# A change to a kernel

A Trainium2 kernel in Tile. Each change is traced through the code before it is run; then its result is given, and at the end why.

## The inputs

From the reference program:

~~~python
kernel_name = 'mk_adj_seq_d1_adj_256_870abe'
def setup_inputs(seed: int = 0):
    np.random.seed(seed)
    _w = jnp.asarray
    def _rec_inputs():
        import jax
        import jax.numpy as jnp
        _gk = jax.random.key(seed)
        x = -9.806e-05 + 1 * jax.random.normal(jax.random.fold_in(_gk, 1), (16, 1024, 256), jnp.float32)
        _a = jax.random.bernoulli(jax.random.fold_in(_gk, 2), 0.00390625, (1024, 1024))
        _a = jnp.logical_or(_a, jnp.swapaxes(_a, -1, -2))
        _a = jnp.logical_or(_a, jnp.eye(1024, dtype=bool))
        _af = _a.astype(jnp.float32)
        _af = _af * jax.random.uniform(jax.random.fold_in(_gk, 3), (1024, 1024), jnp.float32, 0.05, 0.189921)
        adj = _af
        return x, adj
    x, adj = _rec_inputs()
    def _L0_gnn_setup():
        import jax, jax.numpy as jnp
        import numpy as np
        B, C, D = (16, 128, 256)
        key = jax.random.key(seed)
        ks = jax.random.split(key, 12)
        s = 0.05
        return {'h_t': jax.random.normal(ks[0], (B, C, D), jnp.float32), 'A_a': jax.random.normal(ks[1], (C, C), jnp.float32) * s, 'A_m': jax.random.normal(ks[2], (C, C), jnp.float32) * s, 'W1': jax.random.normal(ks[3], (2 * D, D), jnp.float32) * s, 'b1': jax.random.normal(ks[4], (D,), jnp.float32) * s, 'W2': jax.random.normal(ks[5], (D, 1), jnp.float32) * s, 'b2': jax.random.normal(ks[6], (1,), jnp.float32) * s, 'Wa': jax.random.normal(ks[7], (D, D), jnp.float32) * s, 'ba': jax.random.normal(ks[8], (D,), jnp.float32) * s, 'Wm': jax.random.normal(ks[9], (D, D), jnp.float32) * s, 'bm': jax.random.normal(ks[10], (D,), jnp.float32) * s, 'beta1': jnp.float32(1.0), 'beta2': jnp.float32(1.0), 'beta3': jnp.float32(1.0)}
    _L0_gnn_all = _L0_gnn_setup()
    _L0_gnn_in = {k: v for k, v in _L0_gnn_all.items() if k in ('W1', 'b1', 'W2', 'b2', 'Wa', 'ba', 'Wm', 'bm', 'beta1', 'beta2', 'beta3', )}
    del _L0_gnn_all
    return {
        "x": x,
        "adj": adj,
        "L0_gnn_W1": _L0_gnn_in["W1"],
        "L0_gnn_b1": _L0_gnn_in["b1"],
        "L0_gnn_W2": _L0_gnn_in["W2"],
        "L0_gnn_b2": _L0_gnn_in["b2"],
        "L0_gnn_Wa": _L0_gnn_in["Wa"],
        "L0_gnn_ba": _L0_gnn_in["ba"],
        "L0_gnn_Wm": _L0_gnn_in["Wm"],
        "L0_gnn_bm": _L0_gnn_in["bm"],
        "L0_gnn_beta1": _L0_gnn_in["beta1"],
        "L0_gnn_beta2": _L0_gnn_in["beta2"],
        "L0_gnn_beta3": _L0_gnn_in["beta3"],
    }
~~~

## The kernel

This version passes the check below.

~~~python
from contextlib import ExitStack
import concourse.bass as bass
import concourse.tile as tile
from concourse import bass_isa, mybir
from concourse._compat import with_exitstack
from concourse.masks import make_identity
FP = mybir.dt.float32
FR = mybir.dt.float32r
I32 = mybir.dt.int32
AF = mybir.ActivationFunctionType
ALU = mybir.AluOpType
AX = mybir.AxisListType
P = 128
@with_exitstack
def kernel_body(
    ctx: ExitStack,
    tc: tile.TileContext,
    x: bass.AP,
    xT: bass.AP,
    adj: bass.AP,
    adjT: bass.AP,
    W1: bass.AP,
    b1: bass.AP,
    W2: bass.AP,
    b2: bass.AP,
    Wa: bass.AP,
    ba: bass.AP,
    Wm: bass.AP,
    bm: bass.AP,
    beta1: bass.AP,
    beta2: bass.AP,
    beta3: bass.AP,
    out: bass.AP,
):
    nc = tc.nc
    B, N, D = x.shape
    NT = N // P
    DC = D // P
    GB = 4
    NG = B // GB
    GD = GB * D
    W = 64
    NW = P // W
    TW = 5
    E = TW * P
    S = 24
    RC = 5 + S
    BIG = float(N * N)
    assert D == 256 and DC == 2 and NW == 2 and S % 8 == 0
    const = ctx.enter_context(tc.tile_pool(name="const", bufs=1))
    dram = ctx.enter_context(tc.tile_pool(name="dram", bufs=1, space=bass.MemoryType.DRAM))
    table = [dram.tile([N, 2 * GD], FP, name=f"table{g}") for g in range(NG)]
    who = [dram.tile([P, E], FP, name=f"who{w}") for w in range(NT * NW)]
    adj_flat = adjT.rearrange("v (u one) -> (v u) one", one=1)
    x_rows = x.rearrange("b n d -> n b d")
    xT_rows = xT.rearrange("b (c p) n -> p (b c) n", p=P)
    def load_rows(src, n, name):
        t = const.tile([P, n], FP, name=name)
        nc.scalar.dma_start(t, bass.AP(tensor=src.tensor, offset=src.offset, ap=[[0, P], [1, n]]))
        return t
    def load_weights(src, name):
        t = const.tile([P, DC, D], FP, name=name)
        nc.scalar.dma_start(t, src.rearrange("(c p) k -> p c k", p=P))
        return t
    w_u = load_weights(W1[0:D], "w_u")
    w_v = load_weights(W1[D:2 * D], "w_v")
    b1_b = load_rows(b1, D, "b1_b")
    w2_b = load_rows(W2, D, "w2_b")
    b2_b = load_rows(b2, 1, "b2_b")
    def iota(shape, pattern, base, step, name):
        t = const.tile(shape, FP, name=name)
        nc.gpsimd.iota(t, pattern=pattern, base=base, channel_multiplier=step,
                       allow_small_or_imprecise_dtypes=True)
        return t
    ident = const.tile([P, P], FP, name="ident")
    make_identity(nc, ident)
    ones = const.tile([P, 2], FP, name="ones")
    nc.vector.memset(ones[:, 0:1], 1.0)
    nc.vector.memset(ones[:, 1:2], -1.0)
    ukey = const.tile([P, N], FP, name="ukey")
    nc.vector.tensor_tensor_scan(ukey, ones[:, 0:1].to_broadcast([P, N]), ones[:, 1:2].to_broadcast([P, N]),
                                 float(N + 1), ALU.mult, ALU.add)
    slot = iota([P, E], [[1, E]], 0, 0, "slot")
    slot_of = iota([P, TW], [[P, TW]], 0, 1, "slot_of")
    nth = iota([P, S], [[1, S]], 0, 0, "nth")
    place = iota([P, W], [[1, W]], 0, 0, "place")
    row = iota([P, 1], [[0, 1]], 0, 1, "row")
    row_of = iota([P, NW, 2, W], [[W, NW], [0, 2], [1, W]], 0, 0, "row_of")
    mine = const.tile([P, NW, P], FP, name="mine")
    nc.vector.tensor_scalar(mine, row_of.rearrange("p w t v -> p w (t v)"), row, None, ALU.is_equal)
    before = const.tile([P, NW, P], FP, name="before")
    nc.vector.tensor_scalar(before, row_of.rearrange("p w t v -> p w (t v)"), row, None, ALU.is_gt)
    swap = const.tile([P, P], FR, name="swap")
    far = iota([P, NW, W], [[-W, NW], [1, W]], W, 0, "far")
    nc.vector.tensor_scalar(swap, far.rearrange("p w v -> p (w v)"), row, None, ALU.is_equal)
    late = const.tile([P, 1], FP, name="late")
    nc.vector.tensor_scalar(late, row, float(W), None, ALU.is_ge)
    nc.vector.tensor_scalar(before[:, 1, :], before[:, 1, :], late, None, ALU.mult)
    ahead = const.tile([P, NW, W], FP, name="ahead")
    for w in range(NW):
        nc.vector.tensor_copy(ahead[:, w, :], before[:, w, :W])
    uidx = const.tile([P, NT * NW, TW], I32, name="uidx")
    vidx = const.tile([P, NT * NW, TW], I32, name="vidx")
    val = const.tile([P, NT * NW, TW], FP, name="val")
    onehot = const.tile([P, NT * NW, TW, W], mybir.dt.bfloat16, name="onehot")
    thr = const.tile([P, NT], FP, name="thr")
    rest = const.tile([P, NT], FP, name="rest")
    nc.gpsimd.memset(val, 0.0)
    turns = const.tile([P, NT + 1], I32, name="turns")
    main = ctx.enter_context(ExitStack())
    gat = main.enter_context(tc.tile_pool(name="gat", bufs=1))
    one = main.enter_context(tc.tile_pool(name="one", bufs=1))
    big = main.enter_context(tc.tile_pool(name="big", bufs=2))
    pvp = main.enter_context(tc.tile_pool(name="pvp", bufs=NT))
    wk = main.enter_context(tc.tile_pool(name="wk", bufs=3))
    psc = main.enter_context(tc.tile_pool(name="psc", bufs=2, space=bass.MemoryType.PSUM))
    psa = main.enter_context(tc.tile_pool(name="psa", bufs=1, space=bass.MemoryType.PSUM))
    psm = main.enter_context(tc.tile_pool(name="psm", bufs=2, space=bass.MemoryType.PSUM))
    def small(name):
        return psm.tile([P, 512], FP, name="misc")
    def aside(vt):
        return psc.tile([P, GD], FP, name="pc") if vt < EARLY else small("pl")
    def lists(vt):
        key = big.tile([P, N], FP, name="key", bufs=2)
        nc.sync.dma_start(key, adjT[vt * P:(vt + 1) * P, :])
        yield
        R = wk.tile([P, RC], FP, name="R", bufs=2)
        top = R[:, 5:5 + S]
        count = wk.tile([P, 1], FP, name="count", bufs=2)
        unread = one.tile([P, N], mybir.dt.bfloat16, name="unread")
        nc.vector.scalar_tensor_tensor(key, key, 0.0, ukey, ALU.not_equal, ALU.mult)
        nc.scalar.activation(unread, key, AF.Sign, accum_out=count)
        for s in range(0, S, 8):
            yield
            nc.vector.max(top[:, s:s + 8], key)
            if s + 8 < S:
                nc.vector.scalar_tensor_tensor(key, key, top[:, s + 7:s + 8], key, ALU.is_lt, ALU.mult)
        used = wk.tile([P, S], FP, name="used", bufs=2)
        nc.vector.tensor_scalar(used, top, 0.0, None, ALU.is_gt, ALU.add, accum_out=R[:, 0:1])
        nc.vector.memset(R[:, 1:2], 0.0)
        nc.vector.tensor_scalar(R[:, 2:3], row, float(N), float(vt * P * N), ALU.mult, ALU.add)
        nc.vector.memset(R[:, 3:4], 1.0)
        nc.vector.scalar_tensor_tensor(R[:, 4:5], late, -float(W), row, ALU.mult, ALU.add)
        yield
        pw = aside(vt)
        for w in range(NW):
            nc.tensor.matmul(pw[:, w * RC:(w + 1) * RC], mine[:, w, :], R, start=True, stop=True)
        for w in range(NW):
            nc.tensor.matmul(pw[:, NW * RC + w:NW * RC + w + 1], before[:, w, :], R[:, 0:1], start=True, stop=True)
        nc.tensor.matmul(pw[:, NW * RC + NW:NW * RC + NW + 1], ahead.rearrange("p w v -> p (w v)"), R[:, 0:1],
                         start=True, stop=True)
        yield
        Rw = wk.tile([P, NW * RC + NW + 1], FP, name="Rw", bufs=2)
        nc.scalar.copy(Rw, pw[:, :NW * RC + NW + 1])
        held = wk.tile([P, 1], FP, name="held", bufs=2)
        nc.vector.tensor_scalar(held, Rw[:, NW * RC + NW:], -1.0, float(E), ALU.mult, ALU.add)
        nc.vector.tensor_scalar(held, held, 0.0, R[:, 0:1], ALU.max, ALU.min)
        nc.vector.tensor_tensor(rest[:, vt:vt + 1], count, held, ALU.subtract)
        none = wk.tile([P, 1], FP, name="none", bufs=2)
        nc.vector.tensor_scalar(none, held, 0.0, float(N + 1), ALU.is_equal, ALU.mult)
        nc.vector.tensor_scalar(held, held, -1.0, None, ALU.add)
        last = wk.tile([P, 1], FP, name="last", bufs=2)
        nc.vector.scalar_tensor_tensor(used, nth, held, top, ALU.is_equal, ALU.mult, accum_out=last)
        nc.vector.tensor_tensor(thr[:, vt:vt + 1], last, none, ALU.add)
        for w in range(NW):
            i = vt * NW + w
            Rv = Rw[:, w * RC:(w + 1) * RC]
            first = Rw[:, NW * RC + w:NW * RC + w + 1]
            nc.vector.tensor_tensor(Rv[:, 0:1], Rv[:, 0:1], first, ALU.add)
            nc.vector.tensor_copy(Rv[:, 1:2], first)
            early = wk.tile([P, E], FP, name="early", bufs=1)
            nc.vector.tensor_scalar(early, slot, Rv[:, 0:1], None, ALU.is_lt)
            mark = big.tile([P, E], FR, name="made", bufs=1)
            nc.vector.scalar_tensor_tensor(mark, slot, first, early, ALU.is_ge, ALU.mult)
            yield
            nc.sync.dma_start(who[i], mark.bitcast(FP))
            pe = aside(vt)
            for j in range(TW):
                nc.tensor.matmul(pe[:, j * RC:(j + 1) * RC], mark[0:W, j * P:(j + 1) * P].bitcast(FP), Rv[0:W, :],
                                 start=True, stop=True)
            yield
            L = wk.tile([P, TW, RC], FP, name="L", bufs=2)
            nc.scalar.copy(L, pe[:, :TW * RC].rearrange("p (j r) -> p j r", r=RC))
            s_of = wk.tile([P, TW], FP, name="s_of", bufs=2)
            nc.vector.tensor_tensor(s_of, slot_of, L[:, :, 1], ALU.subtract)
            eq = wk.tile([P, TW, S], FP, name="eq", bufs=2)
            nc.vector.tensor_tensor(eq, nth.unsqueeze(1).to_broadcast([P, TW, S]),
                                    s_of.unsqueeze(2).to_broadcast([P, TW, S]), ALU.is_equal)
            nc.vector.tensor_tensor(eq, eq, L[:, :, 5:], ALU.mult)
            k_of = wk.tile([P, TW], FP, name="k_of", bufs=2)
            nc.vector.tensor_reduce(k_of, eq, AX.X, ALU.add)
            nc.vector.tensor_scalar(uidx[:, i, :], k_of, -1.0, float(N), ALU.mult, ALU.add)
            nc.vector.tensor_tensor(k_of, L[:, :, 2], k_of, ALU.subtract)
            nc.vector.scalar_tensor_tensor(k_of, L[:, :, 3], -BIG, k_of, ALU.mult, ALU.add)
            nc.vector.tensor_scalar(vidx[:, i, :], k_of, BIG + N, None, ALU.add)
            nc.vector.tensor_tensor(onehot[:, i], place.unsqueeze(1).to_broadcast([P, TW, W]),
                                    L[:, :, 4:5].to_broadcast([P, TW, W]), ALU.is_equal)
            yield
            for j in range(TW):
                nc.gpsimd.indirect_dma_start(
                    out=val[:, i, j:j + 1], out_offset=None, in_=adj_flat,
                    in_offset=bass.IndirectOffsetOnAxis(ap=vidx[:, i, j:j + 1], axis=0),
                    bounds_check=N * N - 1, oob_is_err=False)
    def count_rest():
        longest = const.tile([P, NT], FP, name="longest")
        nc.gpsimd.partition_all_reduce(longest, rest, P, bass_isa.ReduceOp.max)
        most = const.tile([P, 1], FP, name="most")
        nc.vector.tensor_reduce(most, longest, AX.X, ALU.max)
        nc.vector.tensor_copy(turns[:, :NT], longest)
        nc.vector.tensor_copy(turns[:, NT:], most)
    due = {}
    def after(step, f):
        due.setdefault(step, []).append(f)
    pv, hTs = {}, {}
    def load_hT(k):
        g, nt = divmod(k, NT)
        if g < NG:
            hTs[k] = big.tile([P, GB, DC, P], FP, name="hT")
            nc.sync.dma_start(hTs[k].rearrange("p b c n -> p (b c) n"),
                              xT_rows[:, g * GB * DC:(g + 1) * GB * DC, nt * P:(nt + 1) * P])
    def rows(k):
        g, nt = divmod(k, NT)
        step = yield
        load_hT(k + 1)
        nc.scalar.dma_start(table[g][nt * P:(nt + 1) * P, GD:].rearrange("n (b d) -> n b d", b=GB),
                            x_rows[nt * P:(nt + 1) * P, g * GB:(g + 1) * GB, :])
        hT = hTs.pop(k)
        tab = big.tile([P, GD], FP, name="tab")
        for h in range(2):
            c = slice(2 * h * D, (2 * h + 2) * D)
            for wt in (w_u, w_v):
                p = small("p")
                for bb in range(2):
                    for i in range(DC):
                        nc.tensor.matmul(p[:, bb * D:(bb + 1) * D], hT[:, 2 * h + bb, i, :], wt[:, i, :],
                                         start=(i == 0), stop=(i == DC - 1))
                if wt is w_u:
                    nc.scalar.copy(tab[:, c], p)
                    if h == 1:
                        after(step + 1, lambda: nc.sync.dma_start(table[g][nt * P:(nt + 1) * P, :GD], tab))
                else:
                    def keep(h=h, c=c, p=p):
                        if h == 0:
                            pv[k] = pvp.tile([P, GD], FP, name="pv")
                        nc.vector.tensor_tensor(pv[k][:, c].rearrange("p (b d) -> p b d", b=2),
                                                p.rearrange("p (b d) -> p b d", b=2),
                                                b1_b.unsqueeze(1).to_broadcast([P, 2, D]), ALU.add)
                    after(step + 1, keep)
                if h == 0 or wt is w_u:
                    step = yield
    cuts = {}
    def halves(k):
        top = one.tile([P, GD], FR, name="top")
        nc.scalar.copy(top, pv[k])
        yield
        X = cuts[k] = big.tile([P, NW, GD], FR, name="X")
        low = one.tile([P, GD], FR, name="low")
        nc.vector.tensor_tensor(low, pv[k], top.bitcast(FP), ALU.subtract)
        for w in range(NW):
            s = slice(w * W, (w + 1) * W)
            nc.scalar.copy(X[s, w, :], pv[k][s])
            yield
        for h in range(2):
            c = slice(2 * h * D, (2 * h + 2) * D)
            pl = small("pl")
            nc.tensor.matmul(pl, swap, low[:, c], start=True, stop=True)
            for w in range(NW):
                s = slice((1 - w) * W, (2 - w) * W)
                nc.scalar.copy(X[s, w, c], pl[s])
            yield
        del pv[k]
    NF = 5
    fetched = []
    for i in range(NF):
        t = gat.tile([P, 2 * GD], FP, name=f"fetched{i}")
        nc.gpsimd.memset(t, 0.0)
        fetched.append(t)
    def chain(*gens):
        for gen in gens:
            yield from gen
    EARLY = 4
    engines = mybir.EngineType
    main.enter_context(tc.manual_schedule(
        engines={engines.PE, engines.DVE, engines.Activation, engines.Pool, engines.SP}))
    def do(step):
        for f in due.pop(step, ()):
            f()
    pair = [lists(0), lists(1)]
    next(pair[0])
    load_hT(0)
    next(pair[1])
    all_rows = chain(*[rows(k) for k in range(NG * NT)])
    next(all_rows)
    made = 2
    parts = None
    m = -4 * NT
    while m < 0 or any(pair):
        if m < 0:
            all_rows.send(m - 10)
        if m == 5 - 4 * NT:
            parts = halves(0)
        if parts:
            next(parts, None)
        for i in range(2):
            if pair[i] and not (m < 2 - 4 * NT and i == 1) and next(pair[i], 0) == 0:
                pair[i] = lists(made) if made < EARLY else None
                made += 1
                if pair[i]:
                    next(pair[i])
        do(m - 10)
        m += 1
    do(m - 10)
    w_a = load_weights(Wa, "w_a")
    w_m = load_weights(Wm, "w_m")
    bias = load_rows(bm, D, "bias")
    ba_b = load_rows(ba, D, "ba_b")
    be1 = load_rows(beta1, 1, "be1")
    be2 = load_rows(beta2, 1, "be2")
    be3 = load_rows(beta3, 1, "be3")
    nc.vector.tensor_scalar(ba_b, ba_b, be2, None, ALU.mult)
    nc.vector.scalar_tensor_tensor(bias, bias, be3, ba_b, ALU.mult, ALU.add)
    nc.vector.tensor_scalar(w_a, w_a, be2, None, ALU.mult)
    nc.vector.tensor_scalar(w_m, w_m, be3, None, ALU.mult)
    T = TW * NW
    BS = NG * NT
    def where(n):
        k, s = divmod(n, T)
        g, vt = divmod(k, NT)
        w, j = divmod(s, TW)
        return k, g, vt, w, j
    marks, pcs, accs, hbs, LTs, lefts = {}, {}, {}, {}, {}, {}
    def fetch(n):
        k, g, vt, w, j = where(n)
        nc.gpsimd.indirect_dma_start(
            out=fetched[n % NF], out_offset=None, in_=table[g],
            in_offset=bass.IndirectOffsetOnAxis(ap=uidx[:, vt * NW + w, j:j + 1], axis=0),
            bounds_check=N - 1, oob_is_err=False)
    def load_mark(q):
        marks[q] = big.tile([P, E], FR, name="mark")
        nc.sync.dma_start(marks[q].bitcast(FP), who[q % (NT * NW)])
    def expand(n):
        k, g, vt, w, j = where(n)
        pcs[n] = psc.tile([P, GD], FP, name="pc")
        for h in range(2):
            c = slice(2 * h * D, (2 * h + 2) * D)
            nc.tensor.matmul(pcs[n][:, c], marks[n // TW][:, j * P:(j + 1) * P], cuts[k][:, w, c],
                             start=True, stop=True)
    def left_adj(n):
        k, g, vt, w, j = where(n)
        i = vt * NW + w
        lefts[n] = wk.tile([P, GB, 2, W], FP, name="left")
        nc.scalar.activation(lefts[n][:, :, w, :], onehot[:, i, j, :].unsqueeze(1).to_broadcast([P, GB, W]),
                             AF.Copy, scale=val[:, i, j:j + 1])
    def gate(n):
        k, g, vt, w, j = where(n)
        t = big.tile([P, GB, D], FP, name="t")
        nc.vector.tensor_tensor(t, fetched[n % NF][:, :GD].rearrange("p (b d) -> p b d", b=GB),
                                pcs.pop(n).rearrange("p (b d) -> p b d", b=GB), ALU.add)
        sc = wk.tile([P, GB], FP, name="sc")
        for b in range(GB):
            nc.vector.scalar_tensor_tensor(t[:, b, :], t[:, b, :], 0.0, w2_b,
                                           ALU.max, ALU.mult, accum_out=sc[:, b:b + 1])
        gt = wk.tile([P, GB], FP, name="gt")
        nc.scalar.activation(gt, sc, AF.Sigmoid, bias=b2_b)
        for b in range(GB):
            nc.scalar.activation(lefts[n][:, b, 1 - w, :], lefts[n][:, b, w, :], AF.Copy, scale=gt[:, b:b + 1])
    def aggregate(n):
        k, g, vt, w, j = where(n)
        if j == 0:
            accs[n // TW] = psa.tile([P, GB, D], FP, name="acc")
        left, f = lefts.pop(n), fetched[n % NF]
        for b in range(GB):
            nc.tensor.matmul(accs[n // TW][:, b, :], left[:, b].rearrange("p k v -> p (k v)"),
                             f[:, GD + b * D:GD + (b + 1) * D],
                             start=(j == 0 and b % 2 == 0), stop=(j == TW - 1), skip_group_check=True)
    def window_end(q, step):
        k, w = divmod(q, NW)
        ev = one.tile([P, GB, D], FP, name="ev")
        nc.scalar.copy(ev, accs.pop(q))
        m0, a0 = w * W, (1 - w) * W
        def times_h():
            nc.vector.tensor_tensor(ev[m0:m0 + W], ev[m0:m0 + W], hbs[k][m0:m0 + W], ALU.mult)
        after(step + 1, times_h)
        def turn_over():
            if w == 0:
                LTs[k] = one.tile([P, GB * DC, 2, P], FP, name="LT")
            LT = LTs[k]
            for q in range(2):
                pt = small("pt")
                for i in range(4):
                    b, c = divmod(q * 4 + i, DC)
                    nc.tensor.transpose(pt[:, i * P:(i + 1) * P], ev[:, b, c * P:(c + 1) * P], ident)
                src = pt.rearrange("p (i s) -> p i s", i=4)
                nc.scalar.copy(LT[:, q * 4:q * 4 + 4, 0, w * W:(w + 1) * W], src[:, :, m0:m0 + W])
                nc.scalar.copy(LT[:, q * 4:q * 4 + 4, 1, w * W:(w + 1) * W], src[:, :, a0:a0 + W])
        return turn_over
    def block_end(k, step):
        g, vt = divmod(k, NT)
        hb = hbs[k]
        after(step + 1, lambda: nc.vector.scalar_tensor_tensor(
            hb, hb, be1, bias.unsqueeze(1).to_broadcast([P, GB, D]), ALU.mult, ALU.add))
        for h in range(2):
            pz = small("pz")
            for bb in range(2):
                b = 2 * h + bb
                for i, wt in enumerate((w_m, w_a)):
                    for c in range(DC):
                        nc.tensor.matmul(pz[:, bb * D:(bb + 1) * D], LTs[k][:, b * DC + c, i, :], wt[:, c, :],
                                         start=(i == 0 and c == 0), stop=(i == 1 and c == DC - 1))
                if bb == 0:
                    step = yield
            def add(h=h, pz=pz):
                nc.vector.tensor_tensor(hb[:, 2 * h:2 * h + 2, :], pz.rearrange("p (b d) -> p b d", b=2),
                                        hb[:, 2 * h:2 * h + 2, :], ALU.add)
            after(step + 1, add)
            if h == 1:
                after(step + 2, lambda: nc.sync.dma_start(
                    out[g * GB:(g + 1) * GB, vt * P:(vt + 1) * P, :].rearrange("b p d -> p b d"), hb))
            step = yield
        del hbs[k], LTs[k]
    more = chain(*[lists(vt) for vt in range(EARLY, NT)])
    turn = end = parts = None
    pieces = 4 * NT
    load_mark(0)
    load_mark(1)
    for n in range(2):
        expand(n)
    left_adj(0)
    for n in range(NF):
        fetch(n)
    total = BS * T
    for n in range(total + T):
        k, s = divmod(n, T)
        g, vt = divmod(k, NT)
        if s == 0:
            if k < BS:
                hbs[k] = big.tile([P, GB, D], FP, name="h_blk")
                nc.sync.dma_start(hbs[k], x_rows[vt * P:(vt + 1) * P, g * GB:(g + 1) * GB, :])
            parts = halves(k + 1) if k + 1 < BS else None
        if n % TW == TW - 2 and n + TW < total:
            load_mark(n // TW + 1)
        if 1 <= n <= total:
            aggregate(n - 1)
            if n - 1 + NF < total:
                fetch(n - 1 + NF)
        if n < total:
            gate(n)
            if n + 1 < total:
                left_adj(n + 1)
        do(n)
        if n % TW == 0 and 1 <= n <= total:
            turn = window_end(n // TW - 1, n)
        if n < total:
            next(more, None)
        if s in (2, 8) and turn:
            turn()
            turn = None
        if s == 3 and k > 0:
            end = block_end(k - 1, n)
            next(end)
        elif s in (4, 5, 6) and k > 0:
            end.send(n)
            if s == 6:
                next(end, None)
        if parts and s >= 1:
            next(parts, None)
        if pieces < 4 * min(g + 2, NG) * NT and (s in (0, 1, 7, 9) or s == 8 and vt % 2):
            pieces += 1
            try:
                all_rows.send(n)
            except StopIteration:
                pass
        if n + 2 < total:
            expand(n + 2)
        if n == 60:
            count_rest()
    assert not due and next(more, None) is None
    main.close()
    any_left = nc.values_load(turns[0:1, NT:NT + 1], min_val=0, max_val=N,
                              skip_runtime_bounds_check_because="a count of at most N")
    with tc.If(any_left > 0):
        with ExitStack() as s2:
            fb = s2.enter_context(tc.tile_pool(name="fb", bufs=1))
            fw = s2.enter_context(tc.tile_pool(name="fw", bufs=2))
            fps = s2.enter_context(tc.tile_pool(name="fps", bufs=1, space=bass.MemoryType.PSUM))
            for vt in range(NT):
                hb = fb.tile([P, B, D], FP, name="fb_h")
                nc.sync.dma_start(hb, x_rows[vt * P:(vt + 1) * P, :, :])
                pvb = fb.tile([P, B, D], FP, name="fb_pv")
                for b in range(B):
                    hT = fw.tile([P, DC, P], FP, name="fb_hT")
                    nc.sync.dma_start(hT, xT_rows[:, b * DC:(b + 1) * DC, vt * P:(vt + 1) * P])
                    pp = fps.tile([P, D], FP, name="fb_pp")
                    for c in range(DC):
                        nc.tensor.matmul(pp, hT[:, c, :], w_v[:, c, :], start=(c == 0), stop=(c == DC - 1))
                    nc.vector.tensor_tensor(pvb[:, b, :], pp, b1_b, ALU.add)
                adj_b = fb.tile([P, N], FP, name="fb_adj")
                nc.sync.dma_start(adj_b, adjT[vt * P:(vt + 1) * P, :])
                key = fb.tile([P, N], FP, name="fb_key")
                nc.vector.scalar_tensor_tensor(key, adj_b, 0.0, ukey, ALU.not_equal, ALU.mult)
                nc.vector.scalar_tensor_tensor(key, key, thr[:, vt:vt + 1], key, ALU.is_lt, ALU.mult)
                am = fb.tile([P, 2, B, D], FP, name="fb_am")
                nc.vector.memset(am, 0.0)
                f = fb.tile([P, 2 * GD], FP, name="fb_f")
                nc.vector.memset(f, 0.0)
                n_turns = nc.values_load(turns[0:1, vt:vt + 1], min_val=0, max_val=N,
                                         skip_runtime_bounds_check_because="a count of at most N")
                with tc.For_i(0, n_turns, 1):
                    top = fw.tile([P, 8], FP, name="fb_top")
                    nc.vector.max(top, key)
                    idx = fw.tile([P, 1], I32, name="fb_idx")
                    nc.vector.tensor_scalar(idx, top[:, 0:1], -1.0, float(N), ALU.mult, ALU.add)
                    v1 = fw.tile([P, 1], FP, name="fb_val")
                    pick = fw.tile([P, N], FP, name="fb_pick", bufs=1)
                    nc.vector.scalar_tensor_tensor(pick, ukey, top[:, 0:1], adj_b, ALU.is_equal, ALU.mult,
                                                   accum_out=v1)
                    nc.vector.scalar_tensor_tensor(key, key, top[:, 0:1], key, ALU.is_lt, ALU.mult)
                    for g in range(NG):
                        nc.gpsimd.indirect_dma_start(
                            out=f, out_offset=None, in_=table[g],
                            in_offset=bass.IndirectOffsetOnAxis(ap=idx, axis=0),
                            bounds_check=N - 1, oob_is_err=False)
                        sc = fw.tile([P, GB], FP, name="fb_sc")
                        for b in range(GB):
                            hid = fw.tile([P, D], FP, name="fb_hid")
                            nc.vector.tensor_tensor(hid, f[:, b * D:(b + 1) * D], pvb[:, g * GB + b, :], ALU.add)
                            nc.vector.scalar_tensor_tensor(hid, hid, 0.0, w2_b, ALU.max, ALU.mult,
                                                           accum_out=sc[:, b:b + 1])
                        wt = fw.tile([P, GB], FP, name="fb_wt")
                        nc.scalar.activation(wt, sc, AF.Sigmoid, bias=b2_b)
                        nc.vector.tensor_scalar(wt, wt, v1, None, ALU.mult)
                        for b in range(GB):
                            hu = f[:, GD + b * D:GD + (b + 1) * D]
                            gb = g * GB + b
                            nc.vector.scalar_tensor_tensor(am[:, 0, gb, :], hu, v1, am[:, 0, gb, :],
                                                           ALU.mult, ALU.add)
                            nc.vector.scalar_tensor_tensor(am[:, 1, gb, :], hu, wt[:, b:b + 1], am[:, 1, gb, :],
                                                           ALU.mult, ALU.add)
                nc.vector.tensor_tensor(am[:, 0], am[:, 0], hb, ALU.mult)
                ob = out[:, vt * P:(vt + 1) * P, :].rearrange("b p d -> p b d")
                nc.sync.dma_start(hb, ob)
                for b in range(B):
                    pt = fps.tile([P, 2, DC, P], FP, name="fb_pt")
                    lt = fw.tile([P, 2, DC, P], FP, name="fb_lt")
                    for k in range(2):
                        for c in range(DC):
                            nc.tensor.transpose(pt[:, k, c, :], am[:, k, b, c * P:(c + 1) * P], ident)
                    nc.vector.tensor_copy(lt, pt)
                    pz = fps.tile([P, D], FP, name="fb_pz")
                    for k, w in enumerate((w_m, w_a)):
                        for c in range(DC):
                            nc.tensor.matmul(pz, lt[:, k, c, :], w[:, c, :],
                                             start=(k == 0 and c == 0), stop=(k == 1 and c == DC - 1))
                    nc.vector.tensor_tensor(hb[:, b, :], pz, hb[:, b, :], ALU.add)
                nc.sync.dma_start(ob, hb)
_W = ["W1", "b1", "W2", "b2", "Wa", "ba", "Wm", "bm", "beta1", "beta2", "beta3"]
_OUTS = [((16, 1024, 256), "float32")]
def kernel(**inputs):
    import numpy as _np
    import concourse.bacc as _bacc
    import concourse.tile as _tile
    from concourse import mybir as _mybir
    from concourse.bass_utils import run_bass_kernel_spmd as _run
    nc = _bacc.Bacc("TRN2", target_bir_lowering=False, num_devices=1)
    x, adj = _np.asarray(inputs["x"]), _np.asarray(inputs["adj"])
    laid = {"x": x, "xT": x.transpose(0, 2, 1), "adj": adj, "adjT": adj.T}
    for name in _W:
        a = _np.asarray(inputs["L0_gnn_" + name])
        laid[name] = a if name in ("W1", "Wa", "Wm") else a.reshape(-1)
    arrays, args = {}, []
    for name, a in laid.items():
        a = _np.ascontiguousarray(a)
        arrays[f"in_{name}_dram"] = a
        args.append(nc.dram_tensor(f"in_{name}_dram", a.shape, _mybir.dt.from_np(a.dtype), kind="ExternalInput").ap())
    for i, (shape, dtype) in enumerate(_OUTS):
        dt = _mybir.dt.from_np(_np.dtype(dtype))
        args.append(nc.dram_tensor(f"out_{i}_dram", shape, dt, kind="ExternalOutput").ap())
    with _tile.TileContext(nc) as tc:
        kernel_body(tc, *args)
    r = _run(nc, [arrays], core_ids=[0])
    return r.results[0]["out_0_dram"]
~~~

## The check

Each version is built for the chip and then run in the instruction-level simulator with its race detector on. The run must end, and the outputs must be finite and agree with the reference within bounds. A version can fail by a data race, a semaphore race, a deadlock, NaN or inf, wrong values, a read of memory that it has not written, or a refusal by the build. The simulator fills memory that was never written with NaN and refuses most reads of bytes that still belong to an earlier tile. Tile gives a tile its slot at its first write; tiles of one tag take their slots in the order in which the code first writes them, while other ready work may be reordered; a deadlock over slots is found when the kernel is built. The race detector takes semaphore waits and drains, with what follows from them, as order. Queue order serves between TensorE's matmuls and transposes, except in the row-tile case below; on another engine it does not order a compute instruction's write after an earlier compute instruction's read, whatever the distance. It also counts as data races, when nothing orders them, two engines on one PSUM bank and 32-partition quadrant, reads included; two matmuls from different row tiles of one tiling mode into one bank and quadrant; and two Pool instructions in which different Q7 cores both read or both write the same 16 partitions, the cores being counted from each operand's start partition. A wait on an engine's compute instruction covers its earlier compute instructions. Most reads of SBUF or PSUM bytes last written under another tensor's name are refused, padding included.

## Change 1, to the kernel above

~~~diff
--- before.py
+++ after.py
@@ -3,7 +3,6 @@
 import concourse.tile as tile
 from concourse import bass_isa, mybir
 from concourse._compat import with_exitstack
-from concourse.masks import make_identity
 FP = mybir.dt.float32
 FR = mybir.dt.float32r
 I32 = mybir.dt.int32
@@ -50,7 +49,7 @@
     const = ctx.enter_context(tc.tile_pool(name="const", bufs=1))
     dram = ctx.enter_context(tc.tile_pool(name="dram", bufs=1, space=bass.MemoryType.DRAM))
     table = [dram.tile([N, 2 * GD], FP, name=f"table{g}") for g in range(NG)]
-    who = [dram.tile([P, E], FP, name=f"who{w}") for w in range(NT * NW)]
+    who = [dram.tile([W, E], FP, name=f"who{w}") for w in range(NT * NW)]
     adj_flat = adjT.rearrange("v (u one) -> (v u) one", one=1)
     x_rows = x.rearrange("b n d -> n b d")
     xT_rows = xT.rearrange("b (c p) n -> p (b c) n", p=P)
@@ -67,38 +66,36 @@
     b1_b = load_rows(b1, D, "b1_b")
     w2_b = load_rows(W2, D, "w2_b")
     b2_b = load_rows(b2, 1, "b2_b")
-    def iota(shape, pattern, base, step, name):
-        t = const.tile(shape, FP, name=name)
-        nc.gpsimd.iota(t, pattern=pattern, base=base, channel_multiplier=step,
-                       allow_small_or_imprecise_dtypes=True)
-        return t
-    ident = const.tile([P, P], FP, name="ident")
-    make_identity(nc, ident)
-    ones = const.tile([P, 2], FP, name="ones")
+    def fixed(shape, name, dt=FP):
+        return const.tile(shape, dt, name=name)
+    ones = fixed([P, 2], "ones")
     nc.vector.memset(ones[:, 0:1], 1.0)
     nc.vector.memset(ones[:, 1:2], -1.0)
-    ukey = const.tile([P, N], FP, name="ukey")
+    ukey = fixed([P, N], "ukey")
     nc.vector.tensor_tensor_scan(ukey, ones[:, 0:1].to_broadcast([P, N]), ones[:, 1:2].to_broadcast([P, N]),
                                  float(N + 1), ALU.mult, ALU.add)
-    slot = iota([P, E], [[1, E]], 0, 0, "slot")
-    slot_of = iota([P, TW], [[P, TW]], 0, 1, "slot_of")
-    nth = iota([P, S], [[1, S]], 0, 0, "nth")
-    place = iota([P, W], [[1, W]], 0, 0, "place")
-    row = iota([P, 1], [[0, 1]], 0, 1, "row")
-    row_of = iota([P, NW, 2, W], [[W, NW], [0, 2], [1, W]], 0, 0, "row_of")
-    mine = const.tile([P, NW, P], FP, name="mine")
-    nc.vector.tensor_scalar(mine, row_of.rearrange("p w t v -> p w (t v)"), row, None, ALU.is_equal)
-    before = const.tile([P, NW, P], FP, name="before")
-    nc.vector.tensor_scalar(before, row_of.rearrange("p w t v -> p w (t v)"), row, None, ALU.is_gt)
-    swap = const.tile([P, P], FR, name="swap")
-    far = iota([P, NW, W], [[-W, NW], [1, W]], W, 0, "far")
-    nc.vector.tensor_scalar(swap, far.rearrange("p w v -> p (w v)"), row, None, ALU.is_equal)
-    late = const.tile([P, 1], FP, name="late")
+    upto = fixed([P, E], "upto")
+    nc.vector.tensor_scalar(upto, ukey[:, :E], -1.0, float(N), ALU.mult, ALU.add)
+    rows32 = fixed([P, 32], "rows32")
+    nc.vector.transpose(rows32, upto[:, :32])
+    row = rows32[:, 0:1]
+    for q in range(1, P // 32):
+        sl = slice(32 * q, 32 * q + 32)
+        nc.vector.tensor_scalar(row[sl], row[sl], float(32 * q), None, ALU.add)
+    late = fixed([P, 1], "late")
     nc.vector.tensor_scalar(late, row, float(W), None, ALU.is_ge)
-    nc.vector.tensor_scalar(before[:, 1, :], before[:, 1, :], late, None, ALU.mult)
-    ahead = const.tile([P, NW, W], FP, name="ahead")
+    ahead = fixed([P, P], "ahead")
+    nc.vector.tensor_scalar(ahead[:, :W], upto[:, :W], row, None, ALU.is_gt)
+    nc.vector.tensor_scalar(ahead[:, W:], upto[:, W:P], row, late, ALU.is_gt, ALU.mult)
+    slot_of = fixed([P, NW, TW], "slot_of")
     for w in range(NW):
-        nc.vector.tensor_copy(ahead[:, w, :], before[:, w, :W])
+        nc.vector.tensor_scalar(slot_of[:, w, :], upto[:, :TW], float(P), row, ALU.mult, ALU.add)
+    swap = fixed([P, P], "swap", FR)
+    for w in range(NW):
+        nc.vector.tensor_scalar(swap[:, w * W:(w + 1) * W], upto[:, (1 - w) * W:(2 - w) * W], row, None, ALU.is_equal)
+    ident = fixed([P, P], "ident")
+    nc.vector.tensor_scalar(ident, upto[:, :P], row, None, ALU.is_equal)
+    slot, nth, place = upto, upto[:, :S], upto[:, :W]
     uidx = const.tile([P, NT * NW, TW], I32, name="uidx")
     vidx = const.tile([P, NT * NW, TW], I32, name="vidx")
     val = const.tile([P, NT * NW, TW], FP, name="val")
@@ -137,73 +134,68 @@
                 nc.vector.scalar_tensor_tensor(key, key, top[:, s + 7:s + 8], key, ALU.is_lt, ALU.mult)
         used = wk.tile([P, S], FP, name="used", bufs=2)
         nc.vector.tensor_scalar(used, top, 0.0, None, ALU.is_gt, ALU.add, accum_out=R[:, 0:1])
-        nc.vector.memset(R[:, 1:2], 0.0)
         nc.vector.tensor_scalar(R[:, 2:3], row, float(N), float(vt * P * N), ALU.mult, ALU.add)
         nc.vector.memset(R[:, 3:4], 1.0)
         nc.vector.scalar_tensor_tensor(R[:, 4:5], late, -float(W), row, ALU.mult, ALU.add)
         yield
         pw = aside(vt)
-        for w in range(NW):
-            nc.tensor.matmul(pw[:, w * RC:(w + 1) * RC], mine[:, w, :], R, start=True, stop=True)
-        for w in range(NW):
-            nc.tensor.matmul(pw[:, NW * RC + w:NW * RC + w + 1], before[:, w, :], R[:, 0:1], start=True, stop=True)
-        nc.tensor.matmul(pw[:, NW * RC + NW:NW * RC + NW + 1], ahead.rearrange("p w v -> p (w v)"), R[:, 0:1],
-                         start=True, stop=True)
-        yield
-        Rw = wk.tile([P, NW * RC + NW + 1], FP, name="Rw", bufs=2)
-        nc.scalar.copy(Rw, pw[:, :NW * RC + NW + 1])
+        nc.tensor.matmul(pw[:, 0:1], ahead, R[:, 0:1], start=True, stop=True)
+        yield
+        first = R[:, 1:2]
+        nc.vector.tensor_copy(first, pw[:, 0:1])
         held = wk.tile([P, 1], FP, name="held", bufs=2)
-        nc.vector.tensor_scalar(held, Rw[:, NW * RC + NW:], -1.0, float(E), ALU.mult, ALU.add)
+        nc.vector.tensor_scalar(held, first, -1.0, float(E), ALU.mult, ALU.add)
         nc.vector.tensor_scalar(held, held, 0.0, R[:, 0:1], ALU.max, ALU.min)
+        nc.vector.tensor_tensor(R[:, 0:1], R[:, 0:1], first, ALU.add)
         nc.vector.tensor_tensor(rest[:, vt:vt + 1], count, held, ALU.subtract)
+        early = wk.tile([P, E], FP, name="early", bufs=1)
+        nc.vector.tensor_scalar(early, slot, R[:, 0:1], None, ALU.is_lt)
         none = wk.tile([P, 1], FP, name="none", bufs=2)
         nc.vector.tensor_scalar(none, held, 0.0, float(N + 1), ALU.is_equal, ALU.mult)
         nc.vector.tensor_scalar(held, held, -1.0, None, ALU.add)
+        mark = big.tile([P, E], FP, name="made", bufs=1)
+        nc.vector.scalar_tensor_tensor(mark, slot, first, early, ALU.is_ge, ALU.mult)
         last = wk.tile([P, 1], FP, name="last", bufs=2)
         nc.vector.scalar_tensor_tensor(used, nth, held, top, ALU.is_equal, ALU.mult, accum_out=last)
         nc.vector.tensor_tensor(thr[:, vt:vt + 1], last, none, ALU.add)
+        yield
+        pe = aside(vt)
         for w in range(NW):
-            i = vt * NW + w
-            Rv = Rw[:, w * RC:(w + 1) * RC]
-            first = Rw[:, NW * RC + w:NW * RC + w + 1]
-            nc.vector.tensor_tensor(Rv[:, 0:1], Rv[:, 0:1], first, ALU.add)
-            nc.vector.tensor_copy(Rv[:, 1:2], first)
-            early = wk.tile([P, E], FP, name="early", bufs=1)
-            nc.vector.tensor_scalar(early, slot, Rv[:, 0:1], None, ALU.is_lt)
-            mark = big.tile([P, E], FR, name="made", bufs=1)
-            nc.vector.scalar_tensor_tensor(mark, slot, first, early, ALU.is_ge, ALU.mult)
-            yield
-            nc.sync.dma_start(who[i], mark.bitcast(FP))
-            pe = aside(vt)
+            sl = slice(w * W, (w + 1) * W)
+            nc.sync.dma_start(who[vt * NW + w], mark[sl])
             for j in range(TW):
-                nc.tensor.matmul(pe[:, j * RC:(j + 1) * RC], mark[0:W, j * P:(j + 1) * P].bitcast(FP), Rv[0:W, :],
+                n = w * TW + j
+                nc.tensor.matmul(pe[:, n * RC:(n + 1) * RC], mark[sl, j * P:(j + 1) * P], R[sl, :],
                                  start=True, stop=True)
-            yield
-            L = wk.tile([P, TW, RC], FP, name="L", bufs=2)
-            nc.scalar.copy(L, pe[:, :TW * RC].rearrange("p (j r) -> p j r", r=RC))
-            s_of = wk.tile([P, TW], FP, name="s_of", bufs=2)
-            nc.vector.tensor_tensor(s_of, slot_of, L[:, :, 1], ALU.subtract)
-            eq = wk.tile([P, TW, S], FP, name="eq", bufs=2)
-            nc.vector.tensor_tensor(eq, nth.unsqueeze(1).to_broadcast([P, TW, S]),
-                                    s_of.unsqueeze(2).to_broadcast([P, TW, S]), ALU.is_equal)
-            nc.vector.tensor_tensor(eq, eq, L[:, :, 5:], ALU.mult)
-            k_of = wk.tile([P, TW], FP, name="k_of", bufs=2)
-            nc.vector.tensor_reduce(k_of, eq, AX.X, ALU.add)
-            nc.vector.tensor_scalar(uidx[:, i, :], k_of, -1.0, float(N), ALU.mult, ALU.add)
-            nc.vector.tensor_tensor(k_of, L[:, :, 2], k_of, ALU.subtract)
-            nc.vector.scalar_tensor_tensor(k_of, L[:, :, 3], -BIG, k_of, ALU.mult, ALU.add)
-            nc.vector.tensor_scalar(vidx[:, i, :], k_of, BIG + N, None, ALU.add)
-            nc.vector.tensor_tensor(onehot[:, i], place.unsqueeze(1).to_broadcast([P, TW, W]),
-                                    L[:, :, 4:5].to_broadcast([P, TW, W]), ALU.is_equal)
-            yield
+        yield
+        M = NW * TW
+        L = wk.tile([P, M, RC], FP, name="L", bufs=2)
+        nc.scalar.copy(L, pe[:, :M * RC].rearrange("p (j r) -> p j r", r=RC))
+        s_of = wk.tile([P, M], FP, name="s_of", bufs=2)
+        nc.vector.tensor_tensor(s_of, slot_of.rearrange("p w j -> p (w j)"), L[:, :, 1], ALU.subtract)
+        eq = wk.tile([P, M, S], FP, name="eq", bufs=1)
+        nc.vector.tensor_tensor(eq, nth.unsqueeze(1).to_broadcast([P, M, S]),
+                                s_of.unsqueeze(2).to_broadcast([P, M, S]), ALU.is_equal)
+        nc.vector.tensor_tensor(eq, eq, L[:, :, 5:], ALU.mult)
+        k_of = wk.tile([P, M], FP, name="k_of", bufs=2)
+        nc.vector.tensor_reduce(k_of, eq, AX.X, ALU.add)
+        sl = slice(vt * NW, (vt + 1) * NW)
+        nc.vector.tensor_scalar(uidx[:, sl].rearrange("p w j -> p (w j)"), k_of, -1.0, float(N), ALU.mult, ALU.add)
+        nc.vector.tensor_tensor(k_of, L[:, :, 2], k_of, ALU.subtract)
+        nc.vector.scalar_tensor_tensor(k_of, L[:, :, 3], -BIG, k_of, ALU.mult, ALU.add)
+        nc.vector.tensor_scalar(vidx[:, sl].rearrange("p w j -> p (w j)"), k_of, BIG + N, None, ALU.add)
+        yield
+        nc.vector.tensor_tensor(onehot[:, sl].rearrange("p w j v -> p (w j) v"),
+                                place.unsqueeze(1).to_broadcast([P, M, W]),
+                                L[:, :, 4:5].to_broadcast([P, M, W]), ALU.is_equal)
+        for i in range(vt * NW, (vt + 1) * NW):
             for j in range(TW):
                 nc.gpsimd.indirect_dma_start(
                     out=val[:, i, j:j + 1], out_offset=None, in_=adj_flat,
                     in_offset=bass.IndirectOffsetOnAxis(ap=vidx[:, i, j:j + 1], axis=0),
                     bounds_check=N * N - 1, oob_is_err=False)
+    longest = const.tile([P, NT], FP, name="longest")
     def count_rest():
-        longest = const.tile([P, NT], FP, name="longest")
-        nc.gpsimd.partition_all_reduce(longest, rest, P, bass_isa.ReduceOp.max)
         most = const.tile([P, 1], FP, name="most")
         nc.vector.tensor_reduce(most, longest, AX.X, ALU.max)
         nc.vector.tensor_copy(turns[:, :NT], longest)
@@ -226,10 +218,18 @@
                             x_rows[nt * P:(nt + 1) * P, g * GB:(g + 1) * GB, :])
         hT = hTs.pop(k)
         tab = big.tile([P, GD], FP, name="tab")
-        for h in range(2):
-            c = slice(2 * h * D, (2 * h + 2) * D)
-            for wt in (w_u, w_v):
-                p = small("p")
+        both = psa.tile([P, GD], FP, name="acc") if g == 0 else None
+        def keep(c, p):
+            if c.start == 0:
+                pv[k] = pvp.tile([P, GD], FP, name="pv")
+            m = (c.stop - c.start) // D
+            nc.vector.tensor_tensor(pv[k][:, c].rearrange("p (b d) -> p b d", b=m),
+                                    p.rearrange("p (b d) -> p b d", b=m),
+                                    b1_b.unsqueeze(1).to_broadcast([P, m, D]), ALU.add)
+        for wt in (w_u, w_v):
+            for h in range(2):
+                c = slice(2 * h * D, (2 * h + 2) * D)
+                p = both[:, c] if wt is w_v and g == 0 else small("p")
                 for bb in range(2):
                     for i in range(DC):
                         nc.tensor.matmul(p[:, bb * D:(bb + 1) * D], hT[:, 2 * h + bb, i, :], wt[:, i, :],
@@ -238,14 +238,10 @@
                     nc.scalar.copy(tab[:, c], p)
                     if h == 1:
                         after(step + 1, lambda: nc.sync.dma_start(table[g][nt * P:(nt + 1) * P, :GD], tab))
-                else:
-                    def keep(h=h, c=c, p=p):
-                        if h == 0:
-                            pv[k] = pvp.tile([P, GD], FP, name="pv")
-                        nc.vector.tensor_tensor(pv[k][:, c].rearrange("p (b d) -> p b d", b=2),
-                                                p.rearrange("p (b d) -> p b d", b=2),
-                                                b1_b.unsqueeze(1).to_broadcast([P, 2, D]), ALU.add)
-                    after(step + 1, keep)
+                elif g:
+                    after(step + 1, lambda c=c, p=p: keep(c, p))
+                elif h == 1:
+                    after(step + 1, lambda: keep(slice(0, GD), both))
                 if h == 0 or wt is w_u:
                     step = yield
     cuts = {}
@@ -291,36 +287,42 @@
     next(pair[1])
     all_rows = chain(*[rows(k) for k in range(NG * NT)])
     next(all_rows)
-    made = 2
+    made, at = 2, 0
     parts = None
-    m = -4 * NT
-    while m < 0 or any(pair):
-        if m < 0:
-            all_rows.send(m - 10)
-        if m == 5 - 4 * NT:
+    OP = 4 * NT
+    for m in range(OP):
+        all_rows.send(m - OP - 10)
+        if m == 5:
             parts = halves(0)
         if parts:
             next(parts, None)
-        for i in range(2):
-            if pair[i] and not (m < 2 - 4 * NT and i == 1) and next(pair[i], 0) == 0:
+        for _ in range((m + 1) * 9 * EARLY // OP - m * 9 * EARLY // OP):
+            i = at % 2 if pair[at % 2] else (at + 1) % 2
+            at += 1
+            if pair[i] and next(pair[i], 0) == 0:
                 pair[i] = lists(made) if made < EARLY else None
                 made += 1
                 if pair[i]:
                     next(pair[i])
-        do(m - 10)
-        m += 1
-    do(m - 10)
-    w_a = load_weights(Wa, "w_a")
-    w_m = load_weights(Wm, "w_m")
-    bias = load_rows(bm, D, "bias")
-    ba_b = load_rows(ba, D, "ba_b")
-    be1 = load_rows(beta1, 1, "be1")
-    be2 = load_rows(beta2, 1, "be2")
-    be3 = load_rows(beta3, 1, "be3")
-    nc.vector.tensor_scalar(ba_b, ba_b, be2, None, ALU.mult)
-    nc.vector.scalar_tensor_tensor(bias, bias, be3, ba_b, ALU.mult, ALU.add)
-    nc.vector.tensor_scalar(w_a, w_a, be2, None, ALU.mult)
-    nc.vector.tensor_scalar(w_m, w_m, be3, None, ALU.mult)
+        do(m - OP - 10)
+        if m == OP - 8:
+            w_a = load_weights(Wa, "w_a")
+            w_m = load_weights(Wm, "w_m")
+            bias = load_rows(bm, D, "bias")
+            ba_b = load_rows(ba, D, "ba_b")
+            be1 = load_rows(beta1, 1, "be1")
+            be2 = load_rows(beta2, 1, "be2")
+            be3 = load_rows(beta3, 1, "be3")
+    for i in range(2):
+        for _ in pair[i] or ():
+            pass
+    do(-10)
+    def scale_late():
+        nc.vector.tensor_scalar(ba_b, ba_b, be2, None, ALU.mult)
+        nc.vector.scalar_tensor_tensor(bias, bias, be3, ba_b, ALU.mult, ALU.add)
+        nc.vector.tensor_scalar(w_a, w_a, be2, None, ALU.mult)
+        nc.vector.tensor_scalar(w_m, w_m, be3, None, ALU.mult)
+    after(3, scale_late)
     T = TW * NW
     BS = NG * NT
     def where(n):
@@ -337,7 +339,9 @@
             bounds_check=N - 1, oob_is_err=False)
     def load_mark(q):
         marks[q] = big.tile([P, E], FR, name="mark")
-        nc.sync.dma_start(marks[q].bitcast(FP), who[q % (NT * NW)])
+        src = who[q % (NT * NW)]
+        for h in range(2):
+            nc.scalar.dma_start(marks[q][h * W:(h + 1) * W].bitcast(FP), src)
     def expand(n):
         k, g, vt, w, j = where(n)
         pcs[n] = psc.tile([P, GD], FP, name="pc")
@@ -437,8 +441,6 @@
                 hbs[k] = big.tile([P, GB, D], FP, name="h_blk")
                 nc.sync.dma_start(hbs[k], x_rows[vt * P:(vt + 1) * P, g * GB:(g + 1) * GB, :])
             parts = halves(k + 1) if k + 1 < BS else None
-        if n % TW == TW - 2 and n + TW < total:
-            load_mark(n // TW + 1)
         if 1 <= n <= total:
             aggregate(n - 1)
             if n - 1 + NF < total:
@@ -447,6 +449,8 @@
             gate(n)
             if n + 1 < total:
                 left_adj(n + 1)
+        if n % TW == TW - 1 and n // TW + 2 < total // TW:
+            load_mark(n // TW + 2)
         do(n)
         if n % TW == 0 and 1 <= n <= total:
             turn = window_end(n // TW - 1, n)
@@ -473,7 +477,8 @@
         if n + 2 < total:
             expand(n + 2)
         if n == 60:
-            count_rest()
+            nc.gpsimd.partition_all_reduce(longest, rest, P, bass_isa.ReduceOp.max)
+            after(n + 12, count_rest)
     assert not due and next(more, None) is None
     main.close()
     any_left = nc.values_load(turns[0:1, NT:NT + 1], min_val=0, max_val=N,
~~~

### Trace

1. The hunks, in order.
 - Constants: `make_identity` and the Pool iotas go. `upto`, `rows32`, `row`, `ahead`, `slot_of`, `swap` and `ident` are built on VectorE. `who[*]` becomes [64, 640].
 - `lists`: one `pw` matmul and one `mark`. `pe` now holds 10 blocks of RC = 29 columns for both windows. There are fewer yields.
 - `longest` moves out of `count_rest`.
 - `rows`: loop order becomes `wt` then `h`, and for g == 0 the `w_v` product uses the `psa` tag `acc`.
 - Prologue: 32 steps, 9 * EARLY list calls, late weights and `scale_late`.
 - `load_mark`: two ACT DMAs, issued at another point.
 - Step 60: the all-reduce, with `count_rest` 12 steps later.

2. Constants. The scan starts from 1025 and adds -1, so `ukey[:, i]` = 1024 - i and `upto` = i. The 32x32 block transpose gives `rows32[32b+i, 0]` = i; adding 32, 64 and 96 to the later quadrants gives row = p. `ahead[k, m]` is m > k for m < 64, and for m >= 64 also needs k >= 64: the exclusive count inside each window. `swap[:, 0:64]` compares 64..127 with the row, and the second half compares 0..63, as `far` did. `slot_of` = 128j + p. `ident` is the diagonal. Values close, and each is written before its readers.

3. Space. `row_of`, `mine`, `before`, `far` and `Rw` go. `L` grows from 580 to 1160 bytes in each of 2 slots, and `eq` is 960 bytes either way (480 x 2 or 960 x 1). The total does not grow. PSUM: `pc` 2 x 2 banks, `acc` 2, `misc` 2, so 8 banks; psm has exactly two slots for all `small(...)` tiles.

4. The `pe` matmuls. `mark[sl, ...]` and `R[sl, :]` have partitions 0..63 for w = 0 and 64..127 for w = 1. Output columns run n * 29 for n = 0..9, up to 290 fp32 = 1160 bytes, all in one bank, on all four quadrants. Question: does queue order cover n = 4 against n = 5? They are 64-row tiles at rows 0 and 64 of one tiling mode. The Trainium skill's PSUM page says different row tiles may not write one bank at the same time and software must synchronise them. No wait stands between them. The old code used `mark[0:W]` and `Rv[0:W, :]` for both windows, one row tile. This is a PE-PE race, met when the kernel runs.

5. `rows`. Still four sends per block. For g == 0, `both` gets columns 0:512 in send 3 and 512:1024 in send 4, and `keep(slice(0, GD), both)` runs one step later. The next `both` is first written two steps after that, so `acc` with one slot is free. Block 7 ends at m = 31, step -11; its `keep` falls in `do(-10)`, before the main loop. `halves(0)` at m = 5 comes after `pv[0]` was traced in `do` at m = 4. Closed.

6. `load_mark`. At n = 4 it loads mark 2 into the slot of mark 0. The last expansion with mark 0 is `expand(4)`, traced at n = 2, so the PE reads are earlier in the code. First use of mark 2 is `expand(10)` at n = 8. Both partition halves are written. Closed.

7. The new rhythm of `lists` against the two `misc` slots. Segments: 1 key DMA; 2 `R`; 3, 4, 5 the three max rounds; 6 `pw`; 7 `first` to `mark`; 8 `pe`; 9 `L`; 10 one-hot, which chains into the next list's segment 1. The period is 9 calls instead of 12. With `next(more)` called once per n from n = 0, list i of `more` has `pw` at 9i + 5 (5, 14, 23, 32), `pe` at 9i + 7 (7, 16, 25, 34) and the `L` copy one step later.

8. n = 7 and n = 16. At n = 7 (s = 7) `pe` may be joined by one `p` of `rows`, giving two tiles. At n = 16 (s = 6), pz h = 1 from n = 15 and `pe` make two, and `halves` has no `pl` left. Closed.

9. n = 25: k = 2, s = 5, list vt = 6. `do(25)` frees pz h = 0. In code order:
 - `next(more, None)`: `pe = aside(vt)` is a `small`, first slot. Its reader `nc.scalar.copy(L, pe...)` is traced at n = 26, on ACT.
 - `end.send(n)`: `block_end` took h = 0 at s = 3 and 4, so this is `pz = small("pz")` for h = 1, with only bb = 0 matmuls before the yield. Second slot. Its bb = 1 matmuls come at n = 26 and its reader at `do(27)`.
 - `next(parts, None)`: `halves(3)` has `top` at s = 1, `X`/`low` at 2, the w = 1 copy at 3, h = 0 `pl` at 4 and h = 1 `pl` at s = 5: a third `small`.

10. Who can free a slot for that `pl`? `pz` needs its n = 26 matmuls, behind `nc.tensor.matmul(pl, swap, low...)` on PE. `pe` needs the n = 26 `L` copy on ACT, behind `nc.scalar.copy(X[s, w, c], pl[s])` of n = 25, which needs the `pl` matmul. `main.enter_context(tc.manual_schedule(engines={engines.PE, ... engines.Activation ...}))` covers both engines. Read as keeping their traced order, it closes both paths into a cycle. The implementation of that context is not printed; free reordering on ACT would open the cycle.

11. Did the old rhythm meet this? Old `pe` came at 7, 10, 19, 22, 31, 34, 43, 46, never s = 5. Old `pw` hit s = 5 only at n = 5, where k = 0 and no `pz` exists. At n = 34 (s = 4), old and new alike, `pz` h = 0 gets its last matmuls before `pl`, and VectorE's add in `do(35)` frees it without PE or ACT waiting ahead. At new n = 32 (s = 2), `pt` q = 0 is read by ACT at once and gives its slot to q = 1. So n = 25 is the one new crossing.

12. The rest. `scale_late` runs at n = 3, before the first use of `w_m` and `w_a` at n = 13. `rest` for vt = 7 is written at 27 + 6 = n 33, before the all-reduce at 60. `count_rest` at 72 precedes `values_load`. Closed.

13. Weighing. Two faults stand: the slot cycle at n = 25, fixed by traced order and found when the kernel is built, and the row-tile race in `pe`, which is certain but seen only once the kernel runs. The build comes first, so the forecast is a deadlock. If the context lets ACT run the `L` copy early, the race is what shows.

Verdict before the run: it deadlocks (chance of passing: 3 in 100).

### Result

The version deadlocked.

~~~text
DeadlockException: Deadlock detected!
Tile misc_1949 (needed by I-1950, InstMatmult from kernel.py::262) is waiting for a slot of tag 'misc' (without tag= or offset=, a tile's tag is its name) of pool 'psm' (bufs=2); all of that tag's slots are held by misc_1931, misc_1944.
If the tiles on a line above must be live at the same time, raise bufs= for their tag or give some of them another tag.
  line 583, in kernel: with _tile.TileContext(nc) as tc:
~~~

## Trying a fix

Steps 9 and 10 found it: misc_1931 is `pe`, misc_1944 `pz`, misc_1949 the `pl` of I-1950. Keeping `more` off s = 5 fits its nine-call period; step 4's race needs one row tile, hence full-height `mark` against `R` zeroed outside each window.

~~~diff
--- before.py
+++ after.py
@@ -148,4 +148,7 @@
         nc.vector.tensor_scalar(held, held, 0.0, R[:, 0:1], ALU.max, ALU.min)
         nc.vector.tensor_tensor(R[:, 0:1], R[:, 0:1], first, ALU.add)
+        Rw = wk.tile([P, NW, RC], FP, name="Rw", bufs=2)
+        nc.vector.tensor_scalar(Rw[:, 1, :], R, late, None, ALU.mult)
+        nc.vector.tensor_tensor(Rw[:, 0, :], R, Rw[:, 1, :], ALU.subtract)
         nc.vector.tensor_tensor(rest[:, vt:vt + 1], count, held, ALU.subtract)
         early = wk.tile([P, E], FP, name="early", bufs=1)
@@ -166,5 +169,5 @@
             for j in range(TW):
                 n = w * TW + j
-                nc.tensor.matmul(pe[:, n * RC:(n + 1) * RC], mark[sl, j * P:(j + 1) * P], R[sl, :],
+                nc.tensor.matmul(pe[:, n * RC:(n + 1) * RC], mark[:, j * P:(j + 1) * P], Rw[:, w, :],
                                  start=True, stop=True)
         yield
@@ -455,5 +458,5 @@
         if n % TW == 0 and 1 <= n <= total:
             turn = window_end(n // TW - 1, n)
-        if n < total:
+        if n < total and s != 5:
             next(more, None)
         if s in (2, 8) and turn:
~~~

Nine list calls per ten steps pin `pw` to s = 6 and `pe` to s = 8, read at 7 and 9. At s = 8 the `pt` tiles pass through the other slot, so two suffice. The last list ends at n = 40, in time. All `pe` matmuls now use 128 rows; masking is exact, and `Rw` adds 464 bytes where more was freed. `Rw` is written before the yield, ahead of the other list's `made`. A hidden third fault remains the main risk. Chance of passing: 84 in 100.

The patched version passed the check.

The run confirms that the two-slot cycle is gone and that no race is reported in `pe`; the patched version was not run on a chip. It cures both faults. It gives up one list call in every ten steps and the use of `R` without a masked copy. Neither the `s != 5` hunk nor the pair that brings in `Rw` was tested alone.

## Why change 1 failed

One rule decides the failing run. From the message: a tile waits until one of its tag's two slots is released, so the last access of at least one of the two holders must not wait, directly or through other instructions, for the third `misc` tile's first write. A second rule bears on step 4's fault. From the Trainium skill's PSUM page: matmuls from different row tiles must not write one bank and quadrant at the same time. Before the change, a list took twelve calls, which kept `pe` off s = 5, and every `pe` matmul read partitions 0..63.

On a chip. The build stops while the instructions are being ordered, so no program exists and nothing reaches a chip.

The trace in hindsight. The forecast of a deadlock was right. Steps 9 and 10 decided it. Step 11's "the one new crossing" holds for cycles, but it passes over n = 14 (s = 4), where `pw`, `pz` for h = 0 and `pl` also meet. There VectorE frees `pw` and `pz` at n = 15 without waiting for `pl`, so no cycle forms. Step 10 rested on the unprinted `manual_schedule`; the result settles that the cycle is not reordered away.

Step 4's second fault was not reached by the failing run, so no message shows it. It follows from the Trainium skill's PSUM page.

To carry over. When a change alters how many calls an interleaved generator takes, recompute at which steps it draws from a shared tag, and check every step where more tiles are live than the tag has slots. Ask for each holder whether its last access, or anything that access waits for, waits for the waiting instruction, through data or through an engine's fixed order. If that holds for every holder, with the order on those engines fixed as `manual_schedule` fixes it here, the wait is a cycle; one holder that can finish without the waiting instruction is enough to open it.
